# A change to a kernel

A Trainium2 kernel in raw Bass. Each change is traced through the code before it is run; then its result is given, and at the end why.

## The inputs

The reference program's inputs, by name, type and shape:

~~~text
dense_ctx: float32 [1024, 16]
ids: int32 [1024, 32]
tbl_0: float32 [12500, 16]
tbl_1: float32 [1250, 16]
tbl_2: float32 [12500, 16]
tbl_3: float32 [125000, 16]
tbl_4: float32 [12500, 16]
tbl_5: float32 [1250, 16]
tbl_6: float32 [1250, 16]
tbl_7: float32 [1000, 16]
tbl_8: float32 [1000, 16]
tbl_9: float32 [1250, 16]
tbl_10: float32 [12500, 16]
tbl_11: float32 [12500, 16]
tbl_12: float32 [125000, 16]
tbl_13: float32 [125000, 16]
tbl_14: float32 [1250, 16]
tbl_15: float32 [12500, 16]
tbl_16: float32 [12500, 16]
tbl_17: float32 [125000, 16]
tbl_18: float32 [1250, 16]
tbl_19: float32 [1000, 16]
tbl_20: float32 [1000, 16]
tbl_21: float32 [125000, 16]
tbl_22: float32 [125000, 16]
tbl_23: float32 [125000, 16]
tbl_24: float32 [125000, 16]
tbl_25: float32 [1000, 16]
tbl_26: float32 [12500, 16]
tbl_27: float32 [125000, 16]
tbl_28: float32 [12500, 16]
tbl_29: float32 [1250, 16]
tbl_30: float32 [125000, 16]
tbl_31: float32 [1000, 16]
W_top1: float32 [208, 512]
b_top1: float32 [512]
W_top2: float32 [512, 256]
b_top2: float32 [256]
W_top3: float32 [256, 1]
L0_rec_W0: float32 [32, 32, 64]
L0_rec_W1: float32 [32, 64, 64]
L0_rec_W2: float32 [32, 64, 64]
~~~

## The kernel

This version passes the check below.

~~~python
from contextlib import ExitStack
import concourse.bass as bass
from concourse import mybir
F32 = mybir.dt.float32
I32 = mybir.dt.int32
ALU = mybir.AluOpType
ACT = mybir.ActivationFunctionType
AX_X = mybir.AxisListType.X
P = 128
BATCH = 1024
FIELDS = 32
DIM = 16
MAPS = 64
DENSE = 16
HID1, HID2 = 512, 256
ROWS = [12500, 1250, 12500, 125000, 12500, 1250, 1250, 1000, 1000, 1250, 12500, 12500, 125000, 125000, 1250,
        12500, 12500, 125000, 1250, 1000, 1000, 125000, 125000, 125000, 125000, 1000, 12500, 125000, 12500,
        1250, 125000, 1000]
COLS = BATCH * DIM
HALF = 512
PAIR = 2 * HALF
ROWS_OF = [32, 32] + [64] * 15
STEPS = len(ROWS_OF)
FIRST_ROW = [sum(ROWS_OF[:s]) for s in range(STEPS + 1)]
QUART = P // FIELDS
GATHERS_OF = [n // QUART for n in ROWS_OF]
GATHERS = max(GATHERS_OF)
TILES = FIELDS * MAPS // P
SHIFT = [13, 14, 15, 16] + list(range(1, 13))
LOW = 4
GROUP = 2
X0_ROWS = FIELDS + max(SHIFT)
SLOTS = 24
RING = 4
POOL_RING = 4
POOL_OF = {0: (0, 0), STEPS - 2: (5, 4), STEPS - 1: (5, 4)}
POOL_COUNT = [POOL_OF.get(s, (3, 3)) for s in range(STEPS)]
POOL_BEFORE = {0: [], 3: [2, 3, 5], 4: [2, 3, 4, 5], 5: [2, 3, 4, 5, 5]}
GATHERS_AFTER = {1: [1, 1, 8], 2: [1, 1, 4]}
def columns(s):
    return slice(DIM * FIRST_ROW[s], DIM * FIRST_ROW[s + 1])
def width(s):
    return DIM * ROWS_OF[s]
def half(s):
    return width(s) // 2
def pool_tiles(s, l):
    return list(range(TILES - POOL_COUNT[s][l - 1], TILES)) if l else []
def groups_of(s, l):
    tiles = list(range(TILES - POOL_COUNT[s][l - 1])) if l else list(range(LOW))
    return [tiles[i:i + GROUP] for i in range(0, len(tiles), GROUP)]
STAGES = [(0, 0)] + [x for s in range(STEPS) for x in ((s, 1), (s + 1, 0), (s, 2)) if x[0] < STEPS]
NUMBER = {x: n for n, x in enumerate(STAGES)}
def before(x):
    return sum(len(groups_of(*y)) for y in STAGES[:NUMBER[x]])
def after(x):
    return before(x) + len(groups_of(*x))
def pool_before(x):
    return sum(len(pool_tiles(*y)) for y in STAGES[:NUMBER[x]])
def pool_after(x):
    return pool_before(x) + len(pool_tiles(*x))
LAST = STEPS - 1
CHUNKS = [(0, 5), (5, 9), (9, 13), (13, 16), (16, 17)]
FINAL = len(CHUNKS) - 1
TURN = {end: c for c, (_, end) in enumerate(CHUNKS[:FINAL])}
CHUNK_ROWS = [FIRST_ROW[end] - FIRST_ROW[a] for a, end in CHUNKS]
CHUNK_B = max(CHUNK_ROWS)
def runs(c):
    a, end = CHUNKS[c]
    cuts = [a] + [s for s in range(a + 1, end) if ROWS_OF[s] != ROWS_OF[s - 1]] + [end]
    return list(zip(cuts, cuts[1:]))
def inputs_after(c):
    return sum(2 * 3 * len(runs(i)) for i in range(c + 1)) - (2 if c == FINAL else 0)
H1_TILES, H2_TILES = HID1 // P, HID2 // P
BANKS_OF_CHUNK = 4
PIECES_OF_CHUNK = H1_TILES + H2_TILES + 1
def summed2_after(s):
    return FIRST_ROW[min(s + 1, LAST)] // 2 + (1 if s == LAST else 0)
def slot(s, j):
    return (TILES * s + j) % SLOTS
def cin_tower_kernel(nc, table, ids, id_offset, dense_t, w0_a, w0_b, w0_sq, w1, w2,
                     wt1_a, wt1_b, bt1, wt2, bt2, wt3, x0_rows, out):
    with ExitStack() as ctx:
        def sb(name, shape, dt=F32):
            return ctx.enter_context(nc.sbuf_tensor(name, shape, dt))
        def psum(name, shape):
            return ctx.enter_context(nc.psum_tensor(name, shape, F32))
        def sem(name):
            return ctx.enter_context(nc.semaphore(name))
        ids_sb = sb("ids_sb", [P, BATCH // QUART], I32)
        off_sb = sb("off_sb", [P, 1], I32)
        row_sb = sb("row_sb", [P, BATCH // QUART], I32)
        emb = sb("emb", [P, 2, GATHERS * DIM])
        w0s_sb = sb("w0s_sb", [P, LOW, MAPS])
        wsq_sb = sb("wsq_sb", [P, MAPS])
        w1_sb = sb("w1_sb", [P, TILES, MAPS])
        w2_sb = sb("w2_sb", [P, TILES, MAPS])
        x0g = sb("x0g", [P, PAIR])
        x0bc = sb("x0bc", [P, SLOTS, PAIR])
        prod = sb("prod", [P, RING, GROUP, PAIR])
        squares = sb("squares", [P, PAIR])
        pool_prod = sb("pool_prod", [P, POOL_RING, PAIR])
        x1_sb = sb("x1_sb", [P, PAIR])
        x2_sb = sb("x2_sb", [P, PAIR])
        relu = sb("relu", [P, 3, HALF])
        z = sb("z", [P, 3, BATCH // 2])
        zt_a = sb("zt_a", [P, CHUNK_B])
        zt_b = sb("zt_b", [MAPS + DENSE, BATCH])
        wt1a_sb = sb("wt1a_sb", [P, HID1])
        wt1b_sb = sb("wt1b_sb", [MAPS + DENSE, HID1])
        wt2_sb = sb("wt2_sb", [P, H1_TILES, HID2])
        h1 = sb("h1", [P, H1_TILES, CHUNK_B])
        h2 = sb("h2", [P, H2_TILES, CHUNK_B])
        y_sb = sb("y_sb", [1, CHUNK_B])
        wt3_sb = sb("wt3_sb", [P, HID2 // P])
        bt1_sb = sb("bt1_sb", [P, HID1 // P])
        bt2_sb = sb("bt2_sb", [P, HID2 // P])
        w0a_in = pool_prod[:, 0, 0:LOW * MAPS].rearrange("p (t k) -> p t k", k=MAPS)
        w0b_in = pool_prod[:, 1, 0:LOW * MAPS].rearrange("p (t k) -> p t k", k=MAPS)
        wsq_in = pool_prod[:, 2, 0:MAPS]
        y_ps = [psum(f"y{i}_ps", [P, HALF]) for i in range(2)]
        x1_ps = psum("x1_ps", [P, 2, HALF])
        x2_ps = psum("x2_ps", [P, 2, HALF])
        x0g_ps = psum("x0g_ps", [P, 2, HALF])
        final_ps = [x0g_ps[:, 0, :], x0g_ps[:, 1, :], x1_ps[:, 0, :], x1_ps[:, 1, :]]
        ids_in = sem("ids_in")
        weights_in = sem("weights_in")
        mlp_in = sem("mlp_in")
        rows_done = sem("rows_done")
        gathered = [sem(f"gathered{i}") for i in range(2)]
        scratch_out = [sem(f"scratch_out{i}") for i in range(2)]
        x0g_in = sem("x0g_in")
        bc_in = [sem(f"bc_in{g}") for g in range(TILES // GROUP)]
        w0_ready = sem("w0_ready")
        x0g_placed = sem("x0g_placed")
        squared = sem("squared")
        squares_used = sem("squares_used")
        products = sem("products")
        products_used = sem("products_used")
        pool_products = sem("pool_products")
        pool_products_used = sem("pool_products_used")
        spread_done = [sem(f"spread{l}_done") for l in range(2)]
        copied = [sem(f"copied{l}") for l in range(2)]
        relu_done = [sem(f"relu{l}_done") for l in range(3)]
        summed = [sem(f"summed{l}") for l in range(3)]
        zt_ready = sem("zt_ready")
        zt_last = sem("zt_last")
        mlp_mm = sem("mlp_mm")
        mlp_act = sem("mlp_act")
        stored = sem("stored")
        def y_bank(x):
            return y_ps[NUMBER[x] % 2]
        block = ctx.enter_context(nc.Block())
        @block.sync
        def _(sp):
            def store_rows(s):
                turn, cols = s % 2, columns(s)
                sp.wait_ge(gathered[turn], 16 * sum(GATHERS_OF[turn:s + 1:2]))
                for a, b in ((0, FIELDS), (FIELDS, X0_ROWS)):
                    sp.dma_start(x0_rows[a:b, cols].rearrange("f (q c) -> f q c", q=QUART),
                                 emb[0:QUART * (b - a), turn, 0:DIM * GATHERS_OF[s]]).then_inc(scratch_out[turn], 16)
            def load_x0g(s):
                if s > 0:
                    sp.wait_ge(x0g_placed, s)
                    sp.wait_ge(squared, s)
                rows = bass.AP(x0_rows.tensor, DIM * FIRST_ROW[s],
                               [[COLS, FIELDS], [QUART * COLS, QUART], [1, width(s)]])
                sp.dma_start(x0g[:, 0:width(s)], rows).then_inc(x0g_in, 16)
            def wait_free(k):
                s, j = divmod(k, TILES)
                if j in pool_tiles(s, 2):
                    sp.wait_ge(pool_products, pool_before((s, 2)) + pool_tiles(s, 2).index(j) + 1)
                else:
                    sp.wait_ge(products, before((s, 2)) + j // GROUP + 1)
            def load_tiles(s):
                for j in range(TILES):
                    k = TILES * s + j
                    if k >= SLOTS:
                        wait_free(k - SLOTS)
                    rows = x0_rows[SHIFT[j]:SHIFT[j] + FIELDS, columns(s)].unsqueeze(1).to_broadcast(
                        [FIELDS, QUART, width(s)])
                    sp.dma_start(x0bc[:, slot(s, j), 0:width(s)], rows).then_inc(bc_in[j // GROUP], 16)
            sp.dma_start(ids_sb[:], ids).then_inc(ids_in, 16)
            sp.dma_start(off_sb[:], id_offset).then_inc(ids_in, 16)
            for dst, src in ((w0a_in, w0_a), (w0b_in, w0_b), (wsq_in, w0_sq), (w1_sb[:], w1), (w2_sb[:], w2)):
                sp.dma_start(dst, src).then_inc(weights_in, 16)
            for s in range(STEPS):
                store_rows(s)
                sp.wait_ge(scratch_out[s % 2], 32 * (s // 2 + 1))
                load_x0g(s)
                load_tiles(s)
                if s == 1:
                    for dst, src in ((wt1a_sb[:], wt1_a), (wt1b_sb[:], wt1_b), (wt2_sb[:], wt2), (wt3_sb[:], wt3),
                                     (bt1_sb[:], bt1), (bt2_sb[:], bt2), (zt_b[MAPS:, :], dense_t)):
                        sp.dma_start(dst, src).then_inc(mlp_in, 16)
            sp.wait_ge(stored, 16 * len(CHUNKS))
        @block.gpsimd
        def _(pool):
            def gather(s, a, b):
                turn = s % 2
                if a == 0 and s >= 2:
                    pool.wait_ge(scratch_out[turn], 32 * (s // 2))
                for n in range(a, b):
                    at = FIRST_ROW[s] // QUART + n
                    pool.indirect_dma_start(emb[:, turn, DIM * n:DIM * (n + 1)], None, table,
                                            bass.IndirectOffsetOnAxis(row_sb[:, at:at + 1], 0)
                                            ).then_inc(gathered[turn], 16)
            def layer(s, l, x):
                if not pool_tiles(s, l):
                    return
                gathers = GATHERS_AFTER[l]
                done = 0 if l == 1 else sum(GATHERS_AFTER[1])
                pool.wait_ge(copied[l - 1], 4 * (s + 1))
                for k, j in enumerate(pool_tiles(s, l)):
                    pool.wait_ge(bc_in[j // GROUP], 32 * (s + 1))
                    n = pool_before((s, l)) + k
                    if n >= POOL_RING:
                        pool.wait_ge(pool_products_used, n - POOL_RING + 1)
                    pool.tensor_tensor(pool_prod[:, n % POOL_RING, 0:width(s)], x0bc[:, slot(s, j), 0:width(s)],
                                       x[:, 0:width(s)], ALU.mult).then_inc(pool_products, 1)
                    if s + 2 < STEPS:
                        gather(s + 2, done, done + gathers[k])
                        done += gathers[k]
            pool.wait_ge(ids_in, 32)
            for cols in (slice(0, GATHERS_OF[0]), slice(GATHERS_OF[0], BATCH // QUART)):
                pool.tensor_tensor(row_sb[:, cols], ids_sb[:, cols],
                                   off_sb[:].to_broadcast([P, cols.stop - cols.start]), ALU.add).then_inc(rows_done, 1)
            pool.wait_ge(rows_done, 1)
            gather(0, 0, GATHERS_OF[0])
            pool.wait_ge(rows_done, 2)
            gather(1, 0, GATHERS_OF[1])
            gather(2, 0, GATHERS_OF[2])
            pool.wait_ge(w0_ready, 2)
            for s in range(STEPS):
                layer(s, 1, x1_sb)
                layer(s, 2, x2_sb)
        @block.vector
        def _(dve):
            def product(s, n, group, x, h=None):
                if n >= RING and h != 1:
                    dve.wait_ge(products_used, n - RING + 1)
                at, count = slot(s, group[0]), len(group)
                halves = slice(0, 2) if h is None else slice(h, h + 1)
                out, left = (t.rearrange("p t (h c) -> p t h c", h=2)[:, :, halves, :]
                             for t in (prod[:, n % RING, 0:count, 0:width(s)], x0bc[:, at:at + count, 0:width(s)]))
                right = x[:, halves, 0:half(s)].unsqueeze(1).to_broadcast(list(left.shape))
                made = dve.tensor_tensor(out, left, right, ALU.mult)
                if h != 0:
                    made.then_inc(products, 1)
            def layer0(s):
                dve.wait_ge(x0g_placed, s + 1)
                for g, group in enumerate(groups_of(s, 0)):
                    dve.wait_ge(bc_in[g], 32 * (s + 1))
                    product(s, before((s, 0)) + g, group, x0g_ps)
            def layer(s, l, x):
                for g, group in enumerate(groups_of(s, l)):
                    if l == 1:
                        dve.wait_ge(bc_in[g], 32 * (s + 1))
                    n = before((s, l)) + g
                    if g == 0:
                        for h in range(2):
                            dve.wait_ge(spread_done[l - 1], 4 * s + 2 * h + 2)
                            product(s, n, group, x, h)
                    else:
                        product(s, n, group, x)
            def sums(s, l):
                if l == 2:
                    dve.wait_ge(relu_done[2], summed2_after(LAST))
                else:
                    dve.wait_ge(relu_done[l], s + 1)
                dve.tensor_reduce(z[:, l, FIRST_ROW[s] // 2:FIRST_ROW[s + 1] // 2],
                                  relu[:, l, 0:half(s)].rearrange("p (b d) -> p b d", d=DIM), AX_X,
                                  ALU.add).then_inc(summed[l], 1)
            def last_input():
                dve.wait_ge(summed[2], 1)
                for h in range(2):
                    rows = ROWS_OF[LAST] // 2
                    at = FIRST_ROW[LAST] + rows * h
                    dve.tensor_copy(zt_b[0:MAPS, at:at + rows],
                                    z[MAPS * h:MAPS * (h + 1), 2, FIRST_ROW[LAST] // 2:]).then_inc(zt_last, 1)
            dve.wait_ge(weights_in, 16 * 5)
            dve.tensor_tensor(w0s_sb[:], w0a_in, w0b_in, ALU.add).then_inc(w0_ready, 1)
            dve.tensor_scalar(wsq_sb[:], wsq_in, 1.0 / QUART, None, ALU.mult).then_inc(w0_ready, 1)
            layer0(0)
            for s in range(STEPS):
                layer(s, 1, x1_ps)
                if s < LAST:
                    layer0(s + 1)
                sums(s, 0)
                layer(s, 2, x2_ps)
                sums(s, 1)
            sums(LAST, 2)
            last_input()
        @block.scalar
        def _(act):
            def place_x0g(s):
                act.wait_ge(x0g_in, 16 * (s + 1))
                if s > 0:
                    act.wait_ge(products, after((s - 1, 0)))
                act.activation(x0g_ps[:, :, 0:half(s)], x0g[:, 0:width(s)].rearrange("p (h c) -> p h c", h=2),
                               ACT.Copy).then_inc(x0g_placed, 1)
            def square(s):
                if s > 0:
                    act.wait_ge(squares_used, s)
                act.activation(squares[:, 0:width(s)], x0g[:, 0:width(s)], ACT.Square).then_inc(squared, 1)
            def finish(s, l, x=None, x_sb=None):
                ps = y_bank((s, l))
                act.wait_ge(products_used, after((s, l)))
                if x is not None:
                    for h in range(2):
                        for copy in range(2):
                            act.activation(x[MAPS * copy:MAPS * (copy + 1), h, 0:half(s)],
                                           ps[MAPS * h:MAPS * (h + 1), 0:half(s)], ACT.Relu
                                           ).then_inc(spread_done[l], 1)
                if l == 2 and s < LAST:
                    for b in range(ROWS_OF[s] // 2):
                        cols, at = slice(DIM * b, DIM * (b + 1)), FIRST_ROW[s] // 2 + b
                        act.activation(relu[:, l, cols], ps[:, cols], ACT.Relu,
                                       accum_out=z[:, l, at:at + 1]).then_inc(relu_done[l], 1)
                    return
                if s > 0 and l < 2:
                    act.wait_ge(summed[l], s)
                act.activation(relu[:, l, 0:half(s)], ps[:, 0:half(s)], ACT.Relu).then_inc(relu_done[l], 1)
                if x is not None:
                    act.wait_ge(relu_done[l], s + 1)
                    for h in range(2):
                        for copy in range(2):
                            act.activation(x_sb[MAPS * copy:MAPS * (copy + 1), half(s) * h:half(s) * (h + 1)],
                                           relu[MAPS * h:MAPS * (h + 1), l, 0:half(s)], ACT.Copy
                                           ).then_inc(copied[l], 1)
            def mlp_input(c, layers):
                first = FIRST_ROW[CHUNKS[c][0]]
                for l in layers:
                    if l == 2:
                        act.wait_ge(relu_done[2], summed2_after(CHUNKS[c][1] - 1))
                    else:
                        act.wait_ge(summed[l], CHUNKS[c][1])
                    for a, end in runs(c):
                        rows = slice(FIRST_ROW[a], FIRST_ROW[end])
                        dst = zt_b[0:MAPS, rows] if l == 2 else (
                            zt_a[MAPS * l:MAPS * (l + 1), rows.start - first:rows.stop - first])
                        dst = dst.rearrange("p (s h b) -> p s h b", s=end - a, h=2)
                        for h in range(2):
                            src = z[MAPS * h:MAPS * (h + 1), l, rows.start // 2:rows.stop // 2]
                            act.activation(dst[:, :, h, :], src.rearrange("p (s b) -> p s b", s=end - a),
                                           ACT.Copy).then_inc(zt_ready, 1)
            def hidden1(c):
                n = CHUNK_ROWS[c]
                for j in range(H1_TILES):
                    act.wait_ge(mlp_mm, BANKS_OF_CHUNK * c + (j + 1 if c == FINAL else j // 2 + 1))
                    ps = final_ps[j][:, 0:n] if c == FINAL else x0g_ps[:, j // 2, CHUNK_B * (j % 2):][:, 0:n]
                    act.activation(h1[:, j, 0:n], ps, ACT.Relu, bias=bt1_sb[:, j:j + 1]).then_inc(mlp_act, 1)
            def hidden2(c):
                n = CHUNK_ROWS[c]
                for j in range(H2_TILES):
                    act.wait_ge(mlp_mm, BANKS_OF_CHUNK * c + (H1_TILES + j + 1 if c == FINAL else 3))
                    ps = final_ps[j][:, 0:n] if c == FINAL else x0g_ps[:, 0, CHUNK_B * j:][:, 0:n]
                    act.activation(h2[:, j, 0:n], ps, ACT.Relu, bias=bt2_sb[:, j:j + 1]).then_inc(mlp_act, 1)
            def output(c):
                n, first = CHUNK_ROWS[c], FIRST_ROW[CHUNKS[c][0]]
                act.wait_ge(mlp_mm, BANKS_OF_CHUNK * c + (H1_TILES + H2_TILES + 1 if c == FINAL else 4))
                if c > 0:
                    act.wait_ge(stored, 16 * c)
                ps = final_ps[2] if c == FINAL else x0g_ps[:, 1, :]
                act.activation(y_sb[:, 0:n], ps[0:1, 0:n], ACT.Copy).then_inc(mlp_act, 1)
                act.wait_ge(mlp_act, PIECES_OF_CHUNK * (c + 1))
                act.dma_start(out[first:first + n, :].rearrange("b o -> o b"),
                              y_sb[:, 0:n]).then_inc(stored, 16)
            place_x0g(0)
            square(0)
            finish(0, 0, x1_ps, x1_sb)
            for s in range(STEPS):
                if s - 1 in TURN:
                    hidden2(TURN[s - 1])
                    output(TURN[s - 1])
                if s in TURN:
                    mlp_input(TURN[s], range(3))
                if s < LAST:
                    place_x0g(s + 1)
                    square(s + 1)
                finish(s, 1, x2_ps, x2_sb)
                if s < LAST:
                    finish(s + 1, 0, x1_ps, x1_sb)
                if s in TURN:
                    hidden1(TURN[s])
                if s == LAST:
                    hidden2(TURN[s])
                    output(TURN[s])
                    mlp_input(FINAL, range(2))
                finish(s, 2)
            hidden1(FINAL)
            hidden2(FINAL)
            output(FINAL)
        @block.tensor
        def _(pe):
            def contract(s, ps, w, moving, first, final):
                for h in range(2):
                    made = pe.matmul(ps[MAPS * h:MAPS * (h + 1), 0:half(s)], w,
                                     moving[:, half(s) * h:half(s) * (h + 1)], start=first, stop=final)
                return made
            def wait_bank(x):
                n = NUMBER[x]
                if n >= 2:
                    s, l = STAGES[n - 2]
                    pe.wait_ge(relu_done[l], summed2_after(s) if l == 2 else s + 1)
            def layer0(s):
                wait_bank((s, 0))
                ps = y_bank((s, 0))
                pe.wait_ge(squared, s + 1)
                contract(s, ps, wsq_sb[:], squares[:], True, False).then_inc(squares_used, 1)
                groups = groups_of(s, 0)
                for g, group in enumerate(groups):
                    n = before((s, 0)) + g
                    pe.wait_ge(products, n + 1)
                    for i, t in enumerate(group):
                        made = contract(s, ps, w0s_sb[:, t, :], prod[:, n % RING, i, :], False, t == LOW - 1)
                    made.then_inc(products_used, 1)
            def layer(s, l, w, between={}):
                wait_bank((s, l))
                ps = y_bank((s, l))
                groups, tiles = groups_of(s, l), pool_tiles(s, l)
                for g, group in enumerate(groups):
                    if g in between:
                        between[g]()
                    for k, t in enumerate(tiles):
                        if POOL_BEFORE[len(tiles)][k] == g:
                            n = pool_before((s, l)) + k
                            pe.wait_ge(pool_products, n + 1)
                            contract(s, ps, w[:, t, :], pool_prod[:, n % POOL_RING, :], False,
                                     False).then_inc(pool_products_used, 1)
                    n = before((s, l)) + g
                    pe.wait_ge(products, n + 1)
                    last = g == len(groups) - 1
                    for i, t in enumerate(group):
                        made = contract(s, ps, w[:, t, :], prod[:, n % RING, i, :], g == i == 0,
                                        last and i == len(group) - 1)
                    made.then_inc(products_used, 1)
            def hidden1(c):
                n, first = CHUNK_ROWS[c], FIRST_ROW[CHUNKS[c][0]]
                b = slice(first, first + n)
                pe.wait_ge(zt_ready, inputs_after(c))
                for j in range(H1_TILES):
                    ps, out_f = x0g_ps[:, j // 2, CHUNK_B * (j % 2):][:, 0:n], slice(P * j, P * (j + 1))
                    pe.matmul(ps, wt1a_sb[:, out_f], zt_a[:, 0:n], start=True, stop=False)
                    made = pe.matmul(ps, wt1b_sb[:, out_f], zt_b[:, b], start=False, stop=True)
                    if j % 2 == 1:
                        made.then_inc(mlp_mm, 1)
            def hidden2(c):
                n = CHUNK_ROWS[c]
                pe.wait_ge(mlp_act, PIECES_OF_CHUNK * c + H1_TILES)
                for j in range(H2_TILES):
                    for k in range(H1_TILES):
                        made = pe.matmul(x0g_ps[:, 0, CHUNK_B * j:][:, 0:n], wt2_sb[:, k, P * j:P * (j + 1)],
                                         h1[:, k, 0:n], start=k == 0, stop=k == H1_TILES - 1)
                made.then_inc(mlp_mm, 1)
            def output(c):
                n = CHUNK_ROWS[c]
                pe.wait_ge(mlp_act, PIECES_OF_CHUNK * c + H1_TILES + H2_TILES)
                for k in range(H2_TILES):
                    made = pe.matmul(x0g_ps[0:1, 1, 0:n], wt3_sb[:, k:k + 1], h2[:, k, 0:n], start=k == 0,
                                     stop=k == H2_TILES - 1)
                made.then_inc(mlp_mm, 1)
            def last_chunk():
                n, b = ROWS_OF[LAST], slice(FIRST_ROW[LAST], BATCH)
                pe.wait_ge(zt_ready, inputs_after(FINAL))
                pe.wait_ge(mlp_act, PIECES_OF_CHUNK * FINAL)
                for j in range(H1_TILES):
                    pe.matmul(final_ps[j][:, 0:n], wt1a_sb[:, P * j:P * (j + 1)], zt_a[:, 0:n], start=True, stop=False)
                pe.wait_ge(zt_last, 2)
                for j in range(H1_TILES):
                    pe.matmul(final_ps[j][:, 0:n], wt1b_sb[:, P * j:P * (j + 1)], zt_b[:, b], start=False,
                              stop=True).then_inc(mlp_mm, 1)
                pe.wait_ge(mlp_act, PIECES_OF_CHUNK * FINAL + H1_TILES)
                for j in range(H2_TILES):
                    for k in range(H1_TILES):
                        made = pe.matmul(final_ps[j][:, 0:n], wt2_sb[:, k, P * j:P * (j + 1)], h1[:, k, 0:n],
                                         start=k == 0, stop=k == H1_TILES - 1)
                    made.then_inc(mlp_mm, 1)
                pe.wait_ge(mlp_act, PIECES_OF_CHUNK * FINAL + H1_TILES + H2_TILES)
                for k in range(H2_TILES):
                    made = pe.matmul(final_ps[2][0:1, 0:n], wt3_sb[:, k:k + 1], h2[:, k, 0:n], start=k == 0,
                                     stop=k == H2_TILES - 1)
                made.then_inc(mlp_mm, 1)
            pe.wait_ge(weights_in, 16 * 5)
            pe.wait_ge(w0_ready, 2)
            layer0(0)
            for s in range(STEPS):
                layer(s, 1, w1_sb, {1: lambda: output(TURN[s - 1])} if s - 1 in TURN else {})
                if s < LAST:
                    layer0(s + 1)
                if s in TURN:
                    pe.wait_ge(mlp_in, 16 * 7)
                    hidden1(TURN[s])
                if s == LAST:
                    layer(s, 2, w2_sb, {2: lambda: hidden2(TURN[s]), 4: lambda: output(TURN[s])})
                else:
                    layer(s, 2, w2_sb)
                    if s in TURN:
                        hidden2(TURN[s])
            last_chunk()
def kernel(**inputs):
    import numpy as np
    import concourse.bacc as bacc
    from concourse.bass_utils import run_bass_kernel_spmd
    get = {k: np.asarray(v) for k, v in inputs.items()}
    w0 = get["L0_rec_W0"]
    p = np.arange(P)[:, None]
    left = (p // QUART + np.array(SHIFT)[None, :]) % FIELDS
    maps = np.broadcast_to(p % MAPS, left.shape)
    right = np.broadcast_to((p // QUART + QUART * (p % QUART)) % FIELDS, left.shape)
    low, other = left[:, :LOW], right[:, :LOW]
    twice = (low - other) % FIELDS == FIELDS // 2
    offsets = np.concatenate([[0], np.cumsum(ROWS)[:-1]]).astype(np.int32)
    arrays = {
        "table": np.concatenate([get[f"tbl_{f}"] for f in range(FIELDS)], axis=0),
        "ids": np.concatenate([get["ids"].T[:, FIRST_ROW[s]:FIRST_ROW[s + 1]].reshape(P, -1) for s in range(STEPS)],
                              axis=1),
        "id_offset": np.repeat(offsets, QUART)[:, None],
        "dense_t": get["dense_ctx"].T,
        "w0_a": w0[low, other],
        "w0_b": np.where(twice[:, :, None], np.zeros_like(w0[0, 0]), w0[other, low]),
        "w0_sq": w0[right[:, 0], right[:, 0]],
        "w1": get["L0_rec_W1"][left, maps],
        "w2": get["L0_rec_W2"][left, maps],
        "wt1_a": get["W_top1"][0:P],
        "wt1_b": get["W_top1"][P:],
        "bt1": get["b_top1"].reshape(HID1 // P, P).T,
        "wt2": get["W_top2"].reshape(HID1 // P, P, HID2).transpose(1, 0, 2),
        "bt2": get["b_top2"].reshape(HID2 // P, P).T,
        "wt3": get["W_top3"].reshape(HID2 // P, P).T,
    }
    arrays = {k: np.ascontiguousarray(a) for k, a in arrays.items()}
    nc = bacc.Bacc("TRN2", target_bir_lowering=False, num_devices=1)
    args = [nc.dram_tensor(k, a.shape, mybir.dt.from_np(a.dtype), kind="ExternalInput").ap()
            for k, a in arrays.items()]
    x0_rows = nc.dram_tensor("x0_rows", [X0_ROWS, COLS], F32, kind="Internal").ap()
    out = nc.dram_tensor("out", [BATCH, 1], F32, kind="ExternalOutput").ap()
    cin_tower_kernel(nc, *args, x0_rows, out)
    r = run_bass_kernel_spmd(nc, [arrays], core_ids=[0])
    return r.results[0]["out"]
~~~

## The check

Each version is built for the chip and then run in the instruction-level simulator with its race detector on. The run must end, and the outputs must be finite and agree with the reference within bounds. A version can fail by a data race, a semaphore race, a deadlock, NaN or inf, wrong values, a read of memory that it has not written, or a refusal by the build. The simulator fills memory that was never written with NaN and refuses most reads of bytes that still belong to an earlier tile. The race detector takes semaphore waits and drains, with what follows from them, as order. Queue order serves between TensorE's matmuls and transposes, except in the row-tile case below; on another engine it does not order a compute instruction's write after an earlier compute instruction's read, whatever the distance. It also counts as data races, when nothing orders them, two engines on one PSUM bank and 32-partition quadrant, reads included; two matmuls from different row tiles of one tiling mode into one bank and quadrant; and two Pool instructions in which different Q7 cores both read or both write the same 16 partitions, the cores being counted from each operand's start partition. A wait on an engine's compute instruction covers its earlier compute instructions. Most reads of SBUF or PSUM bytes last written under another tensor's name are refused, padding included.

## Change 1, to the kernel above

~~~diff
--- before.py
+++ after.py
@@ -19,7 +19,7 @@
 COLS = BATCH * DIM
 HALF = 512
 PAIR = 2 * HALF
-ROWS_OF = [32, 32] + [64] * 15
+ROWS_OF = [64] * 16
 STEPS = len(ROWS_OF)
 FIRST_ROW = [sum(ROWS_OF[:s]) for s in range(STEPS + 1)]
 QUART = P // FIELDS
@@ -33,7 +33,7 @@
 SLOTS = 24
 RING = 4
 POOL_RING = 4
-POOL_OF = {0: (0, 0), STEPS - 2: (5, 4), STEPS - 1: (5, 4)}
+POOL_OF = {STEPS - 2: (5, 4), STEPS - 1: (5, 4)}
 POOL_COUNT = [POOL_OF.get(s, (3, 3)) for s in range(STEPS)]
 POOL_BEFORE = {0: [], 3: [2, 3, 5], 4: [2, 3, 4, 5], 5: [2, 3, 4, 5, 5]}
 GATHERS_AFTER = {1: [1, 1, 8], 2: [1, 1, 4]}
@@ -59,9 +59,13 @@
 def pool_after(x):
     return pool_before(x) + len(pool_tiles(*x))
 LAST = STEPS - 1
-CHUNKS = [(0, 5), (5, 9), (9, 13), (13, 16), (16, 17)]
+CHUNKS = [(0, 4), (4, 8), (8, 12), (12, 15), (15, 16)]
 FINAL = len(CHUNKS) - 1
-TURN = {end: c for c, (_, end) in enumerate(CHUNKS[:FINAL])}
+FIRST_A, FIRST_B, SECOND_A, SECOND_B, THIRD = range(5)
+PIECES = {}
+for c, (_, end) in enumerate(CHUNKS[:FINAL]):
+    for piece in (FIRST_A, FIRST_B, SECOND_A, SECOND_B, THIRD):
+        PIECES.setdefault(min(end + min(piece, SECOND_B), LAST), []).append((c, piece))
 CHUNK_ROWS = [FIRST_ROW[end] - FIRST_ROW[a] for a, end in CHUNKS]
 CHUNK_B = max(CHUNK_ROWS)
 def runs(c):
@@ -71,8 +75,10 @@
 def inputs_after(c):
     return sum(2 * 3 * len(runs(i)) for i in range(c + 1)) - (2 if c == FINAL else 0)
 H1_TILES, H2_TILES = HID1 // P, HID2 // P
-BANKS_OF_CHUNK = 4
+SIGNALS_OF_CHUNK = 5
 PIECES_OF_CHUNK = H1_TILES + H2_TILES + 1
+def taken_before(s):
+    return sum(2 if piece in (FIRST_A, FIRST_B) else 1 for i in range(s) for _, piece in PIECES.get(i, []))
 def summed2_after(s):
     return FIRST_ROW[min(s + 1, LAST)] // 2 + (1 if s == LAST else 0)
 def slot(s, j):
@@ -228,7 +234,6 @@
             gather(0, 0, GATHERS_OF[0])
             pool.wait_ge(rows_done, 2)
             gather(1, 0, GATHERS_OF[1])
-            gather(2, 0, GATHERS_OF[2])
             pool.wait_ge(w0_ready, 2)
             for s in range(STEPS):
                 layer(s, 1, x1_sb)
@@ -296,6 +301,9 @@
                 act.wait_ge(x0g_in, 16 * (s + 1))
                 if s > 0:
                     act.wait_ge(products, after((s - 1, 0)))
+                taken = taken_before(s - 1)
+                if taken > 0:
+                    act.wait_ge(mlp_act, taken)
                 act.activation(x0g_ps[:, :, 0:half(s)], x0g[:, 0:width(s)].rearrange("p (h c) -> p h c", h=2),
                                ACT.Copy).then_inc(x0g_placed, 1)
             def square(s):
@@ -343,53 +351,56 @@
                             src = z[MAPS * h:MAPS * (h + 1), l, rows.start // 2:rows.stop // 2]
                             act.activation(dst[:, :, h, :], src.rearrange("p (s b) -> p s b", s=end - a),
                                            ACT.Copy).then_inc(zt_ready, 1)
-            def hidden1(c):
-                n = CHUNK_ROWS[c]
-                for j in range(H1_TILES):
-                    act.wait_ge(mlp_mm, BANKS_OF_CHUNK * c + (j + 1 if c == FINAL else j // 2 + 1))
-                    ps = final_ps[j][:, 0:n] if c == FINAL else x0g_ps[:, j // 2, CHUNK_B * (j % 2):][:, 0:n]
-                    act.activation(h1[:, j, 0:n], ps, ACT.Relu, bias=bt1_sb[:, j:j + 1]).then_inc(mlp_act, 1)
-            def hidden2(c):
-                n = CHUNK_ROWS[c]
-                for j in range(H2_TILES):
-                    act.wait_ge(mlp_mm, BANKS_OF_CHUNK * c + (H1_TILES + j + 1 if c == FINAL else 3))
-                    ps = final_ps[j][:, 0:n] if c == FINAL else x0g_ps[:, 0, CHUNK_B * j:][:, 0:n]
-                    act.activation(h2[:, j, 0:n], ps, ACT.Relu, bias=bt2_sb[:, j:j + 1]).then_inc(mlp_act, 1)
-            def output(c):
+            def hidden1(c, j, signal, ps):
+                act.wait_ge(mlp_mm, SIGNALS_OF_CHUNK * c + signal)
+                act.activation(h1[:, j, 0:CHUNK_ROWS[c]], ps, ACT.Relu, bias=bt1_sb[:, j:j + 1]).then_inc(mlp_act, 1)
+            def hidden2(c, j, signal, ps):
+                act.wait_ge(mlp_mm, SIGNALS_OF_CHUNK * c + signal)
+                act.activation(h2[:, j, 0:CHUNK_ROWS[c]], ps, ACT.Relu, bias=bt2_sb[:, j:j + 1]).then_inc(mlp_act, 1)
+            def output(c, signal, ps):
                 n, first = CHUNK_ROWS[c], FIRST_ROW[CHUNKS[c][0]]
-                act.wait_ge(mlp_mm, BANKS_OF_CHUNK * c + (H1_TILES + H2_TILES + 1 if c == FINAL else 4))
+                act.wait_ge(mlp_mm, SIGNALS_OF_CHUNK * c + signal)
                 if c > 0:
                     act.wait_ge(stored, 16 * c)
-                ps = final_ps[2] if c == FINAL else x0g_ps[:, 1, :]
-                act.activation(y_sb[:, 0:n], ps[0:1, 0:n], ACT.Copy).then_inc(mlp_act, 1)
+                act.activation(y_sb[:, 0:n], ps, ACT.Copy).then_inc(mlp_act, 1)
                 act.wait_ge(mlp_act, PIECES_OF_CHUNK * (c + 1))
-                act.dma_start(out[first:first + n, :].rearrange("b o -> o b"),
-                              y_sb[:, 0:n]).then_inc(stored, 16)
+                act.dma_start(out[first:first + n, :].rearrange("b o -> o b"), y_sb[:, 0:n]).then_inc(stored, 16)
+            def take(c, piece):
+                n = CHUNK_ROWS[c]
+                if piece in (FIRST_A, FIRST_B):
+                    for j in range(2):
+                        hidden1(c, 2 * piece + j, piece + 1, x0g_ps[:, piece, CHUNK_B * j:CHUNK_B * j + n])
+                elif piece in (SECOND_A, SECOND_B):
+                    j = piece - SECOND_A
+                    hidden2(c, j, piece + 1, x0g_ps[:, 0, CHUNK_B * j:CHUNK_B * j + n])
+                else:
+                    output(c, piece + 1, x0g_ps[0:1, 1, 0:n])
+            def last_chunk():
+                n = CHUNK_ROWS[FINAL]
+                for j in range(H1_TILES):
+                    hidden1(FINAL, j, j + 1, final_ps[j][:, 0:n])
+                for j in range(H2_TILES):
+                    hidden2(FINAL, j, H1_TILES + j + 1, final_ps[j][:, 0:n])
+                output(FINAL, H1_TILES + H2_TILES + 1, final_ps[2][0:1, 0:n])
             place_x0g(0)
             square(0)
             finish(0, 0, x1_ps, x1_sb)
             for s in range(STEPS):
-                if s - 1 in TURN:
-                    hidden2(TURN[s - 1])
-                    output(TURN[s - 1])
-                if s in TURN:
-                    mlp_input(TURN[s], range(3))
+                for c, piece in PIECES.get(s, []):
+                    if piece == FIRST_A:
+                        mlp_input(c, range(3))
                 if s < LAST:
                     place_x0g(s + 1)
                     square(s + 1)
                 finish(s, 1, x2_ps, x2_sb)
                 if s < LAST:
                     finish(s + 1, 0, x1_ps, x1_sb)
-                if s in TURN:
-                    hidden1(TURN[s])
+                for c, piece in PIECES.get(s, []):
+                    take(c, piece)
                 if s == LAST:
-                    hidden2(TURN[s])
-                    output(TURN[s])
                     mlp_input(FINAL, range(2))
                 finish(s, 2)
-            hidden1(FINAL)
-            hidden2(FINAL)
-            output(FINAL)
+            last_chunk()
         @block.tensor
         def _(pe):
             def contract(s, ps, w, moving, first, final):
@@ -419,8 +430,8 @@
                 ps = y_bank((s, l))
                 groups, tiles = groups_of(s, l), pool_tiles(s, l)
                 for g, group in enumerate(groups):
-                    if g in between:
-                        between[g]()
+                    for c, piece in between.get(g, []):
+                        mlp(c, piece)
                     for k, t in enumerate(tiles):
                         if POOL_BEFORE[len(tiles)][k] == g:
                             n = pool_before((s, l)) + k
@@ -434,30 +445,29 @@
                         made = contract(s, ps, w[:, t, :], prod[:, n % RING, i, :], g == i == 0,
                                         last and i == len(group) - 1)
                     made.then_inc(products_used, 1)
-            def hidden1(c):
+            def mlp(c, piece):
                 n, first = CHUNK_ROWS[c], FIRST_ROW[CHUNKS[c][0]]
-                b = slice(first, first + n)
-                pe.wait_ge(zt_ready, inputs_after(c))
-                for j in range(H1_TILES):
-                    ps, out_f = x0g_ps[:, j // 2, CHUNK_B * (j % 2):][:, 0:n], slice(P * j, P * (j + 1))
-                    pe.matmul(ps, wt1a_sb[:, out_f], zt_a[:, 0:n], start=True, stop=False)
-                    made = pe.matmul(ps, wt1b_sb[:, out_f], zt_b[:, b], start=False, stop=True)
-                    if j % 2 == 1:
-                        made.then_inc(mlp_mm, 1)
-            def hidden2(c):
-                n = CHUNK_ROWS[c]
-                pe.wait_ge(mlp_act, PIECES_OF_CHUNK * c + H1_TILES)
-                for j in range(H2_TILES):
+                if piece in (FIRST_A, FIRST_B):
+                    if piece == FIRST_A:
+                        pe.wait_ge(zt_ready, inputs_after(c))
+                        if c > 0:
+                            pe.wait_ge(mlp_act, PIECES_OF_CHUNK * c)
+                    for j in range(2):
+                        ps = x0g_ps[:, piece, CHUNK_B * j:CHUNK_B * j + n]
+                        out_f = slice(P * (2 * piece + j), P * (2 * piece + j + 1))
+                        pe.matmul(ps, wt1a_sb[:, out_f], zt_a[:, 0:n], start=True, stop=False)
+                        made = pe.matmul(ps, wt1b_sb[:, out_f], zt_b[:, first:first + n], start=False, stop=True)
+                elif piece in (SECOND_A, SECOND_B):
+                    j = piece - SECOND_A
+                    pe.wait_ge(mlp_act, PIECES_OF_CHUNK * c + H1_TILES)
                     for k in range(H1_TILES):
-                        made = pe.matmul(x0g_ps[:, 0, CHUNK_B * j:][:, 0:n], wt2_sb[:, k, P * j:P * (j + 1)],
+                        made = pe.matmul(x0g_ps[:, 0, CHUNK_B * j:CHUNK_B * j + n], wt2_sb[:, k, P * j:P * (j + 1)],
                                          h1[:, k, 0:n], start=k == 0, stop=k == H1_TILES - 1)
-                made.then_inc(mlp_mm, 1)
-            def output(c):
-                n = CHUNK_ROWS[c]
-                pe.wait_ge(mlp_act, PIECES_OF_CHUNK * c + H1_TILES + H2_TILES)
-                for k in range(H2_TILES):
-                    made = pe.matmul(x0g_ps[0:1, 1, 0:n], wt3_sb[:, k:k + 1], h2[:, k, 0:n], start=k == 0,
-                                     stop=k == H2_TILES - 1)
+                else:
+                    pe.wait_ge(mlp_act, PIECES_OF_CHUNK * c + H1_TILES + H2_TILES)
+                    for k in range(H2_TILES):
+                        made = pe.matmul(x0g_ps[0:1, 1, 0:n], wt3_sb[:, k:k + 1], h2[:, k, 0:n], start=k == 0,
+                                         stop=k == H2_TILES - 1)
                 made.then_inc(mlp_mm, 1)
             def last_chunk():
                 n, b = ROWS_OF[LAST], slice(FIRST_ROW[LAST], BATCH)
@@ -484,18 +494,20 @@
             pe.wait_ge(w0_ready, 2)
             layer0(0)
             for s in range(STEPS):
-                layer(s, 1, w1_sb, {1: lambda: output(TURN[s - 1])} if s - 1 in TURN else {})
+                layer(s, 1, w1_sb)
                 if s < LAST:
                     layer0(s + 1)
-                if s in TURN:
-                    pe.wait_ge(mlp_in, 16 * 7)
-                    hidden1(TURN[s])
-                if s == LAST:
-                    layer(s, 2, w2_sb, {2: lambda: hidden2(TURN[s]), 4: lambda: output(TURN[s])})
-                else:
-                    layer(s, 2, w2_sb)
-                    if s in TURN:
-                        hidden2(TURN[s])
+                between = {}
+                for c, piece in PIECES.get(s, []):
+                    if c == piece == 0:
+                        pe.wait_ge(mlp_in, 16 * 7)
+                    if piece == THIRD:
+                        between.setdefault(4, []).append((c, piece))
+                    elif piece in (SECOND_A, SECOND_B) and (c, FIRST_B) in PIECES[s]:
+                        between.setdefault(2, []).append((c, piece))
+                    else:
+                        mlp(c, piece)
+                layer(s, 2, w2_sb, between)
             last_chunk()
 def kernel(**inputs):
     import numpy as np
~~~

### Trace

1. Hunks in order.
   - `ROWS_OF = [64] * 16`: STEPS 17 to 16, every `width(s)` 1024, `half(s)` 512, GATHERS_OF 16 each.
   - `POOL_OF`: step 0 now has (3, 3) Pool tiles; steps 14 and 15 have (5, 4).
   - `CHUNKS`, `PIECES`, piece constants: the MLP of a chunk is spread over several steps.
   - `SIGNALS_OF_CHUNK` = 5 replaces 4 on `mlp_mm`; `taken_before` is new on `mlp_act`.
   - Pool: `gather(2, ...)` up front is removed.
   - ACT `place_x0g`: extra wait on `mlp_act`, before writing both banks of `x0g_ps`.
   - ACT `hidden1`, `hidden2`, `output`, `take`, `last_chunk`: same reads of `x0g_ps` and `final_ps`, new signal numbers.
   - ACT main loop: pieces are taken after `finish(s + 1, 0)`.
   - PE `layer`: `between` now holds lists of pieces; `mlp` merges the three stages.
   - PE main loop: pieces run at once, at group 2 or at group 4 of `layer(s, 2)`.

2. Shapes. The rows sum to 1024, as BATCH requires. CHUNK_ROWS is 256, 256, 256, 192, 64, so CHUNK_B is 256 as before, and no buffer grows. `runs(c)` gives one run per chunk, so `inputs_after` is 6, 12, 18, 24, 28, matching six `zt_ready` increments per chunk and four for the final one.

3. Gathers. Does step 2 still get all its rows? `layer(0, 1)` has three Pool tiles and issues 1 + 1 + 8; `layer(0, 2)` issues 1 + 1 + 4, for 16 in all. The `a == 0` call waits for `scratch_out[0] >= 32`, which the stores of step 0 supply. SP waits for `gathered[0] >= 256` before those stores, so no step-2 increment can meet that wait early. For s = 13 the same sixteen gathers fill step 15, and s = 14 and 15 issue none. Closed.

4. Step 0 Pool tiles. `pool_prod` slots 0 to 2 first hold `w0_a`, `w0_b` and `w0_sq`. Pool waits `pool.wait_ge(w0_ready, 2)` after DVE has read them, so n = 0 may overwrite slot 0. Pool reads `x1_sb` after `copied[0] >= 4`. For (0, 2), n = 4 waits for `pool_products_used >= 1`, which PE gives inside `layer(0, 1)` at group 2. With 13 DVE tiles there are 7 groups, so POOL_BEFORE entries 2, 3, 5 are all reached. With 11 DVE tiles there are 6 groups and entry 5 is reached as well.

5. Slot reuse in `x0bc`. The last load is k = 255, whose `wait_free(231)` is step 14, tile 7, on DVE. Pool tiles freed in earlier steps are 13 to 15 in both layers, and the wait on layer 2's Pool product covers layer 1's. Step 1 reuses slots 0 to 7 after products of (0, 2); DVE needs only tiles 0 to 3 of step 1 before reaching those, and they go into slots 16 to 19. No cycle here.

6. Piece placement. The step is `min(end + min(piece, 3), 15)`.
   - c = 0, end 4: FIRST_A 4, FIRST_B 5, SECOND_A 6, SECOND_B 7, THIRD 7.
   - c = 1, end 8: 8, 9, 10, 11, 11.
   - c = 2, end 12: 12, 13, 14, 15, 15.
   - c = 3, end 15: all five at 15.
   So PIECES[15] is (2, SECOND_B), (2, THIRD), (3, FIRST_A), (3, FIRST_B), (3, SECOND_A), (3, SECOND_B), (3, THIRD).

7. Early chunk, races on `x0g_ps`. At s = 4 PE writes bank 0 after `layer0(5)`, which waited `products` for both groups of (5, 0), so DVE has read `x0g_ps` and PE may overwrite it. ACT's `take` waits `mlp_mm >= 1` and reads. At s = 5 `place_x0g(6)` waits `mlp_act >= taken_before(5)` = 2, ordering its write after those reads. At s = 6 the value is 4, at s = 7 it is 5, at s = 8 it is 7. The two column ranges of a bank run as completed groups one after the other; the Trainium skill's PSUM page says `first_mm` clears bits and not data, so the second group's start leaves the first result intact.

8. THIRD at s = 7. It runs at group 4 of `layer(7, 2)` and waits `mlp_act >= 6`. ACT takes SECOND_B just before, which PE issued ahead of the layer, so 6 arrives. ACT then waits `mlp_mm >= 5`, supplied by THIRD. Chunk 1's FIRST_A at s = 8 waits `mlp_act >= 7`, met by then. Chunk 2's FIRST_A at s = 12 waits 14, met at s = 11.

9. Reuse of `zt_a`, `h1`, `h2`. `mlp_input(1)` at s = 8 follows ACT's wait for FIRST_B's signal, so PE has finished reading `zt_a`. `h1` is rewritten at s = 8 after ACT waited for SECOND_B's signal. `h2` is rewritten after the wait for THIRD's. These close.

10. s = 15 on PE, where chunks 2 and 3 meet. Does the loop keep their order? First (2, SECOND_B): `(2, FIRST_B) in PIECES[15]` is false, so it runs at once. It waits `mlp_act >= 18` and raises `mlp_mm` to 14. Next (2, THIRD): `between.setdefault(4, [])` defers it into `layer(15, 2)`. Next (3, FIRST_A): it falls to the `else` and runs immediately. It waits `zt_ready >= 24`, then, since c > 0, `pe.wait_ge(mlp_act, PIECES_OF_CHUNK * c)`, which is 21.

11. Can `mlp_act` reach 21 there? Before s = 15 it counts 14 for chunks 0 and 1, plus 2 + 2 + 1 for chunk 2, which makes 19. ACT's `take(2, SECOND_B)` makes it 20. ACT's next piece is (2, THIRD), whose `output` waits `mlp_mm >= 5 * 2 + 5` = 15. The value is 14, and the fifteenth increment, like the deferred matmul, comes only after PE passes its wait for 21. No other engine increments `mlp_act` or `mlp_mm`. PE waits for ACT and ACT waits for PE.

12. Could something supply that signal otherwise? `mlp` increments `mlp_mm` once per piece, and `last_chunk` lies after the loop. ACT has already done `mlp_input(3, ...)` at the head of step 15, so PE does get past `zt_ready` and reaches the 21. The cycle does not depend on timing.

13. Remaining places. Chunk 3's deferral also lists its SECOND pieces at group 2 and its THIRD at group 4, after (2, THIRD); none of that is reached. DVE's `layer(15, 2)` eventually blocks on `products_used` as well, which PE no longer raises, and SP's last wait for `stored >= 80` stays unmet.

14. Weighing. Steps 3 to 9 show ordered accesses up to step 14, with no race or unwritten read found. The mutual wait at s = 15 is certain on every schedule: PE at `mlp_act >= 21` with 20, ACT at `mlp_mm >= 15` with 14. The expected failure is a deadlock.

Verdict before the run: it deadlocks (chance of passing: 2 in 100).

### Result

The version failed with a data race.

~~~text
PsumBankConflict: PSUM bank conflict (core 0): PE WRITE(x0g_ps) and the earlier Activation READ(x0g_ps) both use PSUM bank 6, partitions 0-31, and nothing orders them: the earlier instruction is Activation instruction #798 and engine PE is only synchronized with Activation instructions through #797.
Prior Instruction I-3608 : ACT Activation wait:S[mlp_mm]>=13 out=[dt.float32@h2_set:[[512, 128], [1, 256]]] in=[dt.float32@x0g_ps_set:[[1024, 128], [1, 256]], dt.float32@bt2_sb_set:[[2, 128], [1, 1]], 1, 0] func=ActivationFunctionType.Relu  update:S[mlp_act]++1
Current Instruction I-5335 :  PE Matmult wait:S[mlp_act]>=18 out=[dt.float32@x0g_ps_set+256:[[1024, 128], [1, 256]]] in=[dt.float32@h1_set:[[1024, 128], [1, 256]], dt.float32@wt2_sb_set+128:[[1024, 128], [1, 128]]] start_tensor_calc=True stop_tensor_calc=False tile_size=(128, 128) tile_position=(0, 0) 
~~~

## Trying a fix

In chunk 2, Activation #798 is SECOND_A: it waits `mlp_mm >= 13`, reads columns 0-255 of `x0g_ps` bank 0 and raises `mlp_act` to 19. The PE write at offset 256 of that bank is SECOND_B, and its wait is only 14 + 4 = 18, ending at #797. The change split `hidden2` into two signalled pieces but kept one wait for both. At steps 7 and 11 `layer0(s + 1)` supplies the order through `x0g_placed`; step 15 has no such layer. Chunk 3 has the same slip, 25 where 26 is due. SECOND_B must wait for one more `mlp_act`: adding `j` does so in every chunk. Steps 10 and 11 of the trace also hold: THIRD of chunk 2 must be issued before FIRST_A of chunk 3, whose wait for 21 depends on it.

~~~diff
--- before.py
+++ after.py
@@ -460,5 +460,5 @@
                 elif piece in (SECOND_A, SECOND_B):
                     j = piece - SECOND_A
-                    pe.wait_ge(mlp_act, PIECES_OF_CHUNK * c + H1_TILES)
+                    pe.wait_ge(mlp_act, PIECES_OF_CHUNK * c + H1_TILES + j)
                     for k in range(H1_TILES):
                         made = pe.matmul(x0g_ps[:, 0, CHUNK_B * j:CHUNK_B * j + n], wt2_sb[:, k, P * j:P * (j + 1)],
@@ -502,5 +502,5 @@
                     if c == piece == 0:
                         pe.wait_ge(mlp_in, 16 * 7)
-                    if piece == THIRD:
+                    if piece == THIRD and (c + 1, FIRST_A) not in PIECES[s]:
                         between.setdefault(4, []).append((c, piece))
                     elif piece in (SECOND_A, SECOND_B) and (c, FIRST_B) in PIECES[s]:
~~~

SECOND_B now waits for 19 and 26 in chunks 2 and 3, which cover the SECOND_A reads. At step 15 THIRD of chunk 2 runs at once: it waits for 20, raises `mlp_mm` to 15, and ACT then supplies 21 for FIRST_A. Chunk 3's later waits, 25, 26 and 27, follow ACT's order at groups 2 and 4. The remaining risk is a fault in the tail that the run has not reached; the counts there close at 20 and 28. Chance of passing: 90 in 100.

The patched version passed the check.

The run confirms that both hunks together remove the bank conflict and let step 15 end; neither was tested alone, and the version was not run on a chip. The patch cures the fault. It gives up THIRD of chunk 2 inside `layer(15, 2)`. One reading is off: the wait for 18 is not "ending at #797". The eighteenth increment comes at step 13, and #797 is likely the last copy of `finish(15, 0)` at step 14.

## Why change 1 failed

The rule is in the check and on the Trainium skill's PSUM page: PE and ACT on one bank and quadrant must be ordered, even at disjoint columns. Before the change one signal followed both tiles' matmuls, and ACT read only afterwards.

The second fault has its own rule: an in-order queue must not place a wait ahead of the instruction that the awaited increment depends on.

The page reports a hardware error and wrong reads if such accesses overlap, so the same could happen on a chip if these accesses overlap there (not run).

The trace in hindsight. Step 10 met the failing matmul and passed over it: "so it runs at once. It waits `mlp_act >= 18`". It did not ask whether 18 covered the last reader of bank 0. Step 11 counted to 19 before step 15, so the missing increment was on the page. Step 7 tested bank reuse only for the early chunk and through its placement waits, which `if s < LAST` removes at step 15. Step 14's claim of no race found covered accesses only up to step 14, and its expected failure, a deadlock, was not the one that the run reported.

The deadlock of steps 10 to 12 holds by the code. It is a second fault that no run showed, because the bank conflict comes earlier on PE. The patched version orders chunk 2's THIRD ahead of chunk 3's FIRST_A. Step 13 listed chunk 3's two SECOND pieces at group 2 but did not see that they would repeat the bank 0 conflict (not run).

To carry over. When matmul pieces that share a PSUM bank get separate signals and are spread over loop steps, check for each write that the other engine's last read of that bank and quadrant is covered, by the write's own wait or by an earlier wait and what follows from it, especially in the last step, where guarded work that supplied the order is absent. A fault found further on does not close the accesses before it.
